# A change to a kernel

A Trainium2 kernel in raw Bass. Each change is traced through the code before it is run; then its result is given, and at the end why.

## The inputs

From the reference program:

~~~python
kernel_name = 'mk_prb_d1_jaxref_r8_ec2a3d'
~~~

The reference program's inputs, by name, type and shape:

~~~text
L0_attn_x: float32 [32, 256, 128]
L0_attn_w_down_q: float32 [64, 128]
L0_attn_w_down_kv: float32 [64, 128]
L0_attn_w_up_q: float32 [1024, 64]
L0_attn_w_up_k: float32 [1024, 64]
L0_attn_w_up_v: float32 [1024, 64]
L0_attn_w_out: float32 [128, 1024]
L0_attn_ln_scale: float32 [128]
L0_attn_ln_bias: float32 [128]
L0_ffn_W_fc: float32 [512, 128]
L0_ffn_W_proj: float32 [128, 512]
~~~

## The kernel

This version passes the check below.

~~~python
from contextlib import ExitStack
import numpy as np
import concourse.bass as bass
from concourse import mybir
F32 = mybir.dt.float32
F32R = mybir.dt.float32r
ALU = mybir.AluOpType
ACT = mybir.ActivationFunctionType
AXIS_X = mybir.AxisListType.X
B, S, D = 32, 256, 128
H, DH, L = 16, 64, 64
F = 512
P = 128
TT = S // P
PAIRS = H // 2
STEPS = B * PAIRS
UNROLL = 2
BODY = UNROLL * PAIRS
FC = F // P
LN_EPS = 1e-5
BETA, THRESHOLD, NUM_STEPS = 0.9, 1.0, 5
HEAD = 2
def done(n):
    return n + 1 + HEAD
def beyond(n, end):
    return isinstance(n, int) and n >= end
def build(nc, x, wup, wdown2, wkv_t, wv, wo_t, ln_cols, wfc_t, wproj_t, rope, ident, out):
    ctx = ExitStack()
    with ctx:
        def sb(name, shape, dt=F32):
            return ctx.enter_context(nc.sbuf_tensor(name, shape, dt))
        def pb(name, shape):
            return ctx.enter_context(nc.psum_tensor(name, shape, F32))
        def sem(name):
            return ctx.enter_context(nc.semaphore(name))
        wup_raw = sb("wup_raw", [P, 2, H * DH])
        wup_hi = sb("wup_hi", [P, 2, H * DH], F32R)
        wup_lo = sb("wup_lo", [P, 2, H * DH], F32R)
        wdown_sb = sb("wdown_sb", [P, 2, 2 * L])
        wkv_sb = sb("wkv_sb", [P, L])
        wv_sb = sb("wv_sb", [P, PAIRS, L])
        wo_sb = sb("wo_sb", [P, PAIRS, D])
        wvo_sb = sb("wvo_sb", [P, PAIRS, D])
        ln_sb = sb("ln_sb", [P, 2])
        wfc_sb = sb("wfc_sb", [P, F])
        wproj_sb = sb("wproj_sb", [P, FC, D])
        rope_sb = sb("rope_sb", [P, 2, 2, S])
        ident_sb = sb("ident_sb", [P, P])
        minus_half = sb("minus_half", [P, TT])
        x_sb = sb("x_sb", [P, 2, TT, D])
        xn_sb = sb("xn_sb", [P, 2, TT, D])
        z_sb = sb("z_sb", [P, TT, D])
        stats = sb("stats", [P, 2, TT, 6])
        moments = sb("moments", [P, 2, TT, 2])
        var_eps = sb("var_eps", [P, 2, TT])
        rstd = sb("rstd", [P, 2, TT])
        h_t = sb("h_t", [P, S])
        xn_t = sb("xn_t", [P, S])
        latent = sb("latent", [P, 2, 2, S], F32R)
        ckv = sb("ckv", [P, 2, TT, L])
        relu_sb = sb("relu_sb", [P, FC, S])
        hidden = sb("hidden", [P, FC, S])
        neg_y = sb("neg_y", [P, 2, TT * D])
        mem_t = sb("mem_t", [P, TT * D])
        mem = sb("mem", [P, 2, TT * D])
        spikes = sb("spikes", [P, 2, TT * D])
        acc = sb("acc", [P, TT * D])
        out_sb = sb("out_sb", [P, 2, TT, D])
        cos_sin = sb("cos_sin", [P, 2, 2, 2, S])
        sin_sw = sb("sin_sw", [P, 2, 2, S])
        qk = sb("qk", [P, 2, 2, S])
        qk_hi = sb("qk_hi", [P, 2, 2, S], F32R)
        qk_lo = sb("qk_lo", [P, 2, 2, S], F32R)
        neg_max = sb("neg_max", [P, 2, 2, TT])
        den = sb("den", [P, 2, 2, TT])
        rden = sb("rden", [P, 2, 2, TT])
        prob = sb("prob", [P, 2, 2, TT, S])
        prob_t = sb("prob_t", [P, 2, 2, TT, S])
        u_t = sb("u_t", [P, PAIRS, S])
        ps_qk = [pb(f"ps_qk{i}", [P, 2, S]) for i in range(2)]
        ps_s = [pb(f"ps_s{h}", [P, TT, S]) for h in range(2)]
        ps_t = [pb(f"ps_t{h}", [P, TT, S]) for h in range(2)]
        ps_u = pb("ps_u", [P, 512])
        ps_m = pb("ps_m", [P, 512])
        w_loaded = sem("w_loaded")
        x_loaded = [sem(f"x_loaded{i}") for i in range(2)]
        stored = [sem(f"stored{i}") for i in range(2)]
        setup_dve = sem("setup_dve")
        setup_pool = sem("setup_pool")
        setup_pe = sem("setup_pe")
        dve_waited, pool_waited = sem("dve_waited"), sem("pool_waited")
        up_ready = sem("up_ready")
        rot_ready = sem("rot_ready")
        swapped = [sem(f"swapped{i}") for i in range(2)]
        rope_done = sem("rope_done")
        hi_ready, lo_ready = sem("hi_ready"), sem("lo_ready")
        s_ready = [sem(f"s_ready{h}") for h in range(2)]
        max_ready = [sem(f"max_ready{h}") for h in range(2)]
        exp_done = [sem(f"exp_done{h}") for h in range(2)]
        rden_ready = [sem(f"rden_ready{h}") for h in range(2)]
        p_norm = [sem(f"p_norm{h}") for h in range(2)]
        t_ready = [sem(f"t_ready{h}") for h in range(2)]
        pt_ready = [sem(f"pt_ready{h}") for h in range(2)]
        u_ready = sem("u_ready")
        u_evac = sem("u_evac")
        stats1, aggr1 = sem("stats1"), sem("aggr1")
        eps1, rstd1 = sem("eps1"), sem("rstd1")
        xn_ready = sem("xn_ready")
        stats2, aggr2 = sem("stats2"), sem("aggr2")
        eps2, rstd2 = sem("eps2"), sem("rstd2")
        z_ready = sem("z_ready")
        tr_ready, tr_evac = sem("tr_ready"), sem("tr_evac")
        cc_ready = sem("cc_ready")
        latent_hi, latent_split = sem("latent_hi"), sem("latent_split")
        ckv_mm, ckv_ready = sem("ckv_mm"), sem("ckv_ready")
        fc_ready, relu_done, sq_done = sem("fc_ready"), sem("relu_done"), sem("sq_done")
        y_ready, ny_ready = sem("y_ready"), sem("ny_ready")
        res_ready = sem("res_ready")
        lif = sem("lif")
        out_ready, final_done = sem("out_ready"), sem("final_done")
        LIF_OPS = 3 * NUM_STEPS - 1
        by_engine = {
            "pe": [up_ready, *s_ready, *t_ready, u_ready, tr_ready, cc_ready, ckv_mm, fc_ready, y_ready,
                   out_ready],
            "dve": [rot_ready, *max_ready, *rden_ready, p_norm[0], stats1, aggr1, xn_ready, stats2, aggr2,
                    z_ready, latent_hi, latent_split, lif, final_done],
            "act": [hi_ready, *exp_done, p_norm[1], *pt_ready, u_evac, tr_evac, ckv_ready, relu_done, ny_ready],
            "pool": [rope_done, lo_ready, eps1, rstd1, eps2, rstd2, sq_done, res_ready],
        }
        def start_counters(eng, who):
            for s in by_engine[who]:
                eng.sem_inc(s, HEAD)
        loads = [
            (ln_sb[:, :], ln_cols), (ident_sb[:, :], ident),
            (wdown_sb[:, :, :], wdown2), (wkv_sb[:, :], wkv_t),
            (wup_raw[0:L, :, :], wup), (wup_raw[L:P, :, :], wup),
            (rope_sb[:, :, :, :], rope),
            (wv_sb[:, :, :], wv), (wo_sb[:, :, :], wo_t),
            (wfc_sb[:, :], wfc_t), (wproj_sb[:, :, :], wproj_t),
        ]
        W_ALL = 16 * len(loads)
        x_v = x.rearrange("b (t p) d -> b p t d", p=P)
        out_v = out.rearrange("b (t p) d -> b p t d", p=P)
        block = ctx.enter_context(nc.Block())
        def run(eng, prologue, body):
            prologue()
            with eng.Fori(0, B // UNROLL - 1) as i:
                body(i)
            body(B // UNROLL - 1)
        @block.sync
        def _(sp):
            def load_x(n, par):
                sp.dma_start(x_sb[:, par, :, :], x_v[n]).then_inc(x_loaded[par], 16)
            def exchange(g, s):
                par = s % 2
                sp.wait_ge(rot_ready, done(g))
                for odd in range(2):
                    sp.dma_start(sin_sw[1 - odd::2, par, :, :], cos_sin[odd::2, par, 1, :, :])\
                        .then_inc(swapped[par], 16)
            def prologue():
                load_x(0, 0)
                load_x(1, 1)
                for dst, src in loads:
                    sp.dma_start(dst, src).then_inc(w_loaded, 16)
                for g in range(4):
                    exchange(g, g)
            def body(i):
                for s in range(BODY):
                    g, b0, p = i * BODY + s, s // PAIRS, s % PAIRS
                    b = i * UNROLL + b0
                    if not beyond(g + 4, STEPS):
                        exchange(g + 4, s + 4)
                    if p == 0 and not beyond(b + 2, B):
                        sp.wait_ge(res_ready, done(b))
                        load_x(b + 2, b0)
                    if p == PAIRS - 1:
                        sp.wait_ge(final_done, done(b))
                        sp.dma_start(out_v[b], out_sb[:, b0, :, :]).then_inc(stored[b0], 16)
            run(sp, prologue, body)
            for par in range(2):
                sp.wait_ge(stored[par], 16 * (B // 2) + 16)
        @block.tensor
        def _(pe):
            def project(g, s):
                if s % PAIRS == 0:
                    pe.wait_ge(latent_split, done(batch_of(s)))
                pe.wait_ge(rot_ready, done(g - 2))
                cols = slice((s % PAIRS) * P, (s % PAIRS + 1) * P)
                for which in range(2):
                    bank, rhs = ps_qk[s % 2][:, which, :], latent[:, (s // PAIRS) % 2, which, :]
                    nc.tensor.matmul(bank, wup_hi[:, which, cols], rhs, start=True, stop=False)
                    last = nc.tensor.matmul(bank, wup_lo[:, which, cols], rhs, start=False, stop=True)
                last.then_inc(up_ready, 1)
            def scores(g, s, h):
                if h == 0:
                    pe.wait_ge(lo_ready, done(g))
                pe.wait_ge(exp_done[h], done(g - 1))
                rows, par = slice(h * DH, (h + 1) * DH), s % 2
                parts = ((qk_lo, qk_hi), (qk_hi, qk_lo), (qk_hi, qk_hi))
                for t in range(TT):
                    for n, (q, k) in enumerate(parts):
                        last = nc.tensor.matmul(ps_s[h][:, t, :], q[rows, par, 0, t * P:(t + 1) * P],
                                                k[rows, par, 1, :], start=(n == 0), stop=(n == len(parts) - 1))
                last.then_inc(s_ready[h], 1)
            def transpose_probs(g, s, h):
                pe.wait_ge(p_norm[h], done(g))
                pe.wait_ge(pt_ready[h], done(g - 1))
                for kt in range(TT):
                    for t in range(TT):
                        last = nc.tensor.transpose(ps_t[h][:, kt, t * P:(t + 1) * P],
                                                   prob[:, s % 2, h, t, kt * P:(kt + 1) * P], ident_sb[:, :])
                last.then_inc(t_ready[h], 1)
            def weigh_latents(g, s):
                for h in range(2):
                    pe.wait_ge(pt_ready[h], done(g))
                pe.wait_ge(u_evac, done(g - 1))
                if s % PAIRS == 0:
                    pe.wait_ge(ckv_ready, done(batch_of(s)))
                for kt in range(TT):
                    for h in range(2):
                        last = nc.tensor.matmul(ps_u[h * L:(h + 1) * L, 0:S], ckv[:, (s // PAIRS) % 2, kt, :],
                                                prob_t[:, s % 2, h, kt, :], start=(kt == 0), stop=(kt == TT - 1))
                last.then_inc(u_ready, 1)
            def transpose_inputs(n, par):
                pe.wait_ge(z_ready, done(n))
                pe.wait_ge(final_done, done(n - 2))
                for src, at in ((z_sb[:, :, :], 0), (xn_sb[:, par, :, :], S)):
                    for t in range(TT):
                        last = nc.tensor.transpose(ps_m[:, at + t * P:at + (t + 1) * P], src[:, t, :], ident_sb[:, :])
                last.then_inc(tr_ready, 1)
            def latents(n):
                pe.wait_ge(tr_evac, done(n))
                for which in range(2):
                    last = nc.tensor.matmul(ps_m[:, which * S:(which + 1) * S], wdown_sb[:, which, :], h_t[:, :],
                                            start=True, stop=True)
                last.then_inc(cc_ready, 1)
            def latents_by_token(n):
                pe.wait_ge(latent_split, done(n))
                for t in range(TT):
                    last = nc.tensor.matmul(ps_m[:, t * L:(t + 1) * L], h_t[:, t * P:(t + 1) * P], wkv_sb[:, :],
                                            start=True, stop=True)
                last.then_inc(ckv_mm, 1)
            def ffn_in(n, half):
                if half == 0:
                    pe.wait_ge(ckv_ready, done(n))
                else:
                    pe.wait_ge(relu_done, done(2 * n))
                for j in range(2):
                    c = 2 * half + j
                    last = nc.tensor.matmul(ps_m[:, j * S:(j + 1) * S], wfc_sb[:, c * P:(c + 1) * P], xn_t[:, :],
                                            start=True, stop=True)
                last.then_inc(fc_ready, 1)
            def ffn_out(n):
                pe.wait_ge(sq_done, done(2 * n + 1))
                for t in range(TT):
                    for c in range(FC):
                        last = nc.tensor.matmul(ps_m[:, t * D:(t + 1) * D], hidden[:, c, t * P:(t + 1) * P],
                                                wproj_sb[:, c, :], start=(c == 0), stop=(c == FC - 1))
                last.then_inc(y_ready, 1)
            def attention_out(b, g):
                pe.wait_ge(u_evac, done(g))
                if not beyond(b + 1, B):
                    pe.wait_ge(ny_ready, done(b + 1))
                for t in range(TT):
                    for pair in range(PAIRS):
                        last = nc.tensor.matmul(ps_m[:, t * D:(t + 1) * D], u_t[:, pair, t * P:(t + 1) * P],
                                                wvo_sb[:, pair, :], start=(pair == 0), stop=(pair == PAIRS - 1))
                last.then_inc(out_ready, 1)
            def extras(b, g, b0, p):
                n, par = b + 1, (b0 + 1) % 2
                if p == PAIRS - 1:
                    attention_out(b, g)
                if beyond(n, B):
                    return
                if p == 0:
                    transpose_inputs(n, par)
                elif p == 1:
                    latents(n)
                elif p == 2:
                    latents_by_token(n)
                elif p in (3, 4):
                    ffn_in(n, p - 3)
                elif p == 6:
                    ffn_out(n)
            def prologue():
                start_counters(pe, "pe")
                pe.wait_ge(w_loaded, W_ALL)
                for half in range(2):
                    for j in range(PAIRS // 2):
                        pair = half * PAIRS // 2 + j
                        for h in range(2):
                            rows = slice(h * DH, (h + 1) * DH)
                            last = nc.tensor.matmul((ps_u, ps_m)[half][h * L:(h + 1) * L, j * D:(j + 1) * D],
                                                    wv_sb[rows, pair, :], wo_sb[rows, pair, :],
                                                    start=True, stop=True)
                last.then_inc(setup_pe, 1)
                pe.wait_ge(setup_dve, 3)
                transpose_inputs(0, 0)
                latents(0)
                latents_by_token(0)
                project(0, 0)
                project(1, 1)
                ffn_in(0, 0)
                ffn_in(0, 1)
                project(2, 2)
                project(3, 3)
                scores(0, 0, 0)
                scores(0, 0, 1)
                ffn_out(0)
                for h in range(2):
                    scores(1, 1, h)
                    transpose_probs(0, 0, h)
            def body(i):
                for s in range(BODY):
                    g, b0, p = i * BODY + s, s // PAIRS, s % PAIRS
                    weigh_latents(g, s)
                    for h in range(2):
                        if not beyond(g + 2, STEPS):
                            scores(g + 2, s + 2, h)
                        if not beyond(g + 1, STEPS):
                            transpose_probs(g + 1, s + 1, h)
                        if h == 0:
                            if not beyond(g + 4, STEPS):
                                project(g + 4, s + 4)
                            extras(i * UNROLL + b0, g, b0, p)
            batch_base = {}
            def batch_of(s):
                return batch_base["i"] * UNROLL + s // PAIRS
            def with_base(f):
                def g(i):
                    batch_base["i"] = i
                    f(i)
                return g
            batch_base["i"] = 0
            run(pe, prologue, with_base(body))
        @block.scalar
        def _(act):
            def exponentials(g, s, h):
                act.wait_ge(max_ready[h], done(g))
                act.wait_ge(t_ready[h], done(g - 2))
                for t in range(TT):
                    last = nc.scalar.activation(prob[:, s % 2, h, t, :], ps_s[h][:, t, :], ACT.Exp,
                                                bias=neg_max[:, s % 2, h, t:t + 1],
                                                accum_out=den[:, s % 2, h, t:t + 1])
                last.then_inc(exp_done[h], 1)
            def copy_transposed(g, s, h):
                act.wait_ge(t_ready[h], done(g))
                act.wait_ge(u_ready, done(g - 2))
                nc.scalar.copy(prob_t[:, s % 2, h, :, :], ps_t[h][:, :, :]).then_inc(pt_ready[h], 1)
            def leading(g, s):
                act.wait_ge(rope_done, done(g))
                act.wait_ge(s_ready[1], done(g - 2))
                nc.scalar.copy(qk_hi[:, s % 2, :, :], qk[:, s % 2, :, :]).then_inc(hi_ready, 1)
            def divide_b(g, s):
                act.wait_ge(rden_ready[1], done(g))
                for t in range(TT):
                    last = nc.scalar.activation(prob[:, s % 2, 1, t, :], prob[:, s % 2, 1, t, :], ACT.Copy,
                                                scale=rden[:, s % 2, 1, t:t + 1])
                last.then_inc(p_norm[1], 1)
            def copy_u(g, s):
                act.wait_ge(u_ready, done(g))
                if s % PAIRS == 0:
                    act.wait_ge(out_ready, done(batch_base["i"] * UNROLL + s // PAIRS - 1))
                nc.scalar.copy(u_t[:, s % PAIRS, :], ps_u[:, 0:S]).then_inc(u_evac, 1)
            def copy_inputs(n):
                act.wait_ge(tr_ready, done(n))
                act.wait_ge(w_loaded, W_ALL)
                nc.scalar.activation(h_t[:, :], ps_m[:, 0:S], ACT.Identity, bias=ln_sb[:, 1:2], scale=ln_sb[:, 0:1])
                nc.scalar.copy(xn_t[:, :], ps_m[:, S:2 * S]).then_inc(tr_evac, 1)
            def copy_latents(n, par):
                act.wait_ge(ckv_mm, done(n))
                nc.scalar.copy(ckv[:, par, :, :], ps_m[:, 0:TT * L].rearrange("p (t l) -> p t l", t=TT))\
                    .then_inc(ckv_ready, 1)
            def relu(n, half):
                act.wait_ge(fc_ready, done(2 * n + half))
                nc.scalar.activation(relu_sb[:, 2 * half:2 * half + 2, :],
                                     ps_m[:, :].rearrange("p (c s) -> p c s", c=2), ACT.Relu).then_inc(relu_done, 1)
            def negate_y(n, par):
                act.wait_ge(y_ready, done(n))
                nc.scalar.mul(neg_y[:, par, :], ps_m[:, 0:TT * D], -1.0).then_inc(ny_ready, 1)
            def prologue():
                start_counters(act, "act")
                copy_inputs(0)
                copy_latents(0, 0)
                relu(0, 0)
                relu(0, 1)
                leading(0, 0)
                exponentials(0, 0, 0)
                exponentials(0, 0, 1)
                divide_b(0, 0)
                leading(1, 1)
                negate_y(0, 0)
                exponentials(1, 1, 0)
                copy_transposed(0, 0, 0)
                exponentials(1, 1, 1)
                copy_transposed(0, 0, 1)
                divide_b(1, 1)
                leading(2, 2)
            def body(i):
                for s in range(BODY):
                    g, b0, p = i * BODY + s, s // PAIRS, s % PAIRS
                    n, par = i * UNROLL + b0 + 1, (b0 + 1) % 2
                    for h in range(2):
                        if not beyond(g + 2, STEPS):
                            exponentials(g + 2, s + 2, h)
                        if not beyond(g + 1, STEPS):
                            copy_transposed(g + 1, s + 1, h)
                        if h == 0 and not beyond(n, B):
                            if p == 0:
                                copy_inputs(n)
                            elif p == 2:
                                copy_latents(n, par)
                            elif p in (3, 4):
                                relu(n, p - 3)
                            elif p == 6:
                                negate_y(n, par)
                        if h == 0:
                            copy_u(g, s)
                    if not beyond(g + 2, STEPS):
                        divide_b(g + 2, s + 2)
                    if not beyond(g + 3, STEPS):
                        leading(g + 3, s + 3)
            batch_base = {"i": 0}
            def with_base(i):
                batch_base["i"] = i
                body(i)
            run(act, prologue, with_base)
        @block.vector
        def _(dve):
            def rotate(g, s):
                dve.wait_ge(up_ready, done(g))
                dve.wait_ge(rope_done, done(g - 2))
                for which in range(2):
                    last = nc.vector.tensor_tensor(
                        cos_sin[:, s % 2, :, which, :],
                        ps_qk[s % 2][:, which, :].unsqueeze(1).to_broadcast([P, 2, S]),
                        rope_sb[:, which, :, :], ALU.mult)
                last.then_inc(rot_ready, 1)
            def row_max(g, s, h):
                dve.wait_ge(s_ready[h], done(g))
                dve.wait_ge(exp_done[h], done(g - 2))
                nc.vector.tensor_reduce(neg_max[:, s % 2, h, :], ps_s[h][:, :, :], AXIS_X, ALU.max,
                                        negate=True).then_inc(max_ready[h], 1)
            def reciprocals(g, s, h):
                dve.wait_ge(exp_done[h], done(g))
                dve.wait_ge(p_norm[h], done(g - 2))
                nc.vector.reciprocal(rden[:, s % 2, h, :], den[:, s % 2, h, :]).then_inc(rden_ready[h], 1)
            def divide_a(g, s):
                dve.wait_ge(rden_ready[0], done(g))
                for t in range(TT):
                    last = nc.vector.tensor_scalar(prob[:, s % 2, 0, t, :], prob[:, s % 2, 0, t, :],
                                                   rden[:, s % 2, 0, t:t + 1], None, ALU.mult)
                last.then_inc(p_norm[0], 1)
            def moments_of(n, par, which):
                src, st, ag = ((x_sb, stats1, aggr1), (xn_sb, stats2, aggr2))[which]
                if which == 0:
                    dve.wait_ge(x_loaded[par], 16 * (n // 2 if isinstance(n, int) else batch_base["i"] + 1) + 16)
                    dve.wait_ge(aggr1, done(n - 1))
                else:
                    dve.wait_ge(xn_ready, done(n))
                    dve.wait_ge(aggr2, done(n - 1))
                for t in range(TT):
                    last = nc.vector.bn_stats(stats[:, which, t, :], src[:, par, t, :])
                last.then_inc(st, 1)
                dve.wait_ge(st, done(n))
                dve.wait_ge((xn_ready, z_ready)[which], done(n - 1))
                dve.sem_inc(dve_waited, 1)
                for t in range(TT):
                    last = nc.vector.bn_aggr(moments[:, which, t, :], stats[:, which, t, :])
                last.then_inc(ag, 1)
            def normalise(n, par, which):
                if which == 0:
                    dve.wait_ge(rstd1, done(n))
                    dve.wait_ge(res_ready, done(n - 2))
                    dve.wait_ge(tr_ready, done(n - 2))
                    src, dst, ready = x_sb[:, par, :, :], xn_sb[:, par, :, :], xn_ready
                else:
                    dve.wait_ge(rstd2, done(n))
                    dve.wait_ge(tr_ready, done(n - 1))
                    src, dst, ready = xn_sb[:, par, :, :], z_sb[:, :, :], z_ready
                for t in range(TT):
                    last = nc.vector.tensor_scalar(dst[:, t, :], src[:, t, :], moments[:, which, t, 0:1],
                                                   rstd[:, which, t:t + 1], ALU.subtract, ALU.mult)
                last.then_inc(ready, 1)
            def split_latents(n, par):
                dve.wait_ge(cc_ready, done(n))
                both = ps_m[:, :].rearrange("p (w s) -> p w s", w=2)
                nc.vector.tensor_copy(latent[:, par, :, :], both).then_inc(latent_hi, 1)
                dve.wait_ge(latent_hi, done(n))
                low = latent[L:P, par, :, :]
                nc.vector.tensor_tensor(low, both[L:P, :, :], low.bitcast(F32), ALU.subtract)\
                    .then_inc(latent_split, 1)
            def integrate(b, par, k):
                if k == 0:
                    dve.wait_ge(ny_ready, done(b))
                dve.wait_ge(lif, done(b * LIF_OPS + k - 1))
                ny = neg_y[:, par, :]
                step, op = (k + 2) // 3, (k + 2) % 3
                m_old = ny if step == 1 else mem[:, (step - 1) % 2, :]
                if k == 0:
                    ins = nc.vector.tensor_scalar(spikes[:, 0, :], ny, -THRESHOLD, None, ALU.is_lt)
                elif k == LIF_OPS - 1:
                    dve.wait_ge(res_ready, done(b))
                    ins = nc.vector.scalar_tensor_tensor(acc[:, :], spikes[:, (NUM_STEPS - 1) % 2, :],
                                                         1.0 / NUM_STEPS, acc[:, :], ALU.mult, ALU.add)
                elif op == 0:
                    ins = nc.vector.scalar_tensor_tensor(mem_t[:, :], m_old, BETA, ny, ALU.mult, ALU.add)
                elif op == 1:
                    ins = nc.vector.scalar_tensor_tensor(mem[:, step % 2, :], m_old, -THRESHOLD, mem_t[:, :],
                                                         ALU.is_lt, ALU.add)
                else:
                    ins = nc.vector.scalar_tensor_tensor(spikes[:, step % 2, :], mem[:, step % 2, :], -THRESHOLD,
                                                         spikes[:, (step - 1) % 2, :], ALU.is_lt, ALU.add)
                ins.then_inc(lif, 1)
            def finish(b, par):
                dve.wait_ge(out_ready, done(b))
                dve.wait_ge(lif, done(b * LIF_OPS + LIF_OPS - 1))
                dve.wait_ge(stored[par], 16 * (batch_base["i"] + 1))
                nc.vector.tensor_tensor(out_sb[:, par, :, :].rearrange("p t d -> p (t d)"), ps_m[:, 0:TT * D],
                                        acc[:, :], ALU.add).then_inc(final_done, 1)
            def prologue():
                start_counters(dve, "dve")
                for par in range(2):
                    dve.sem_inc(stored[par], 16)
                for n in range(2):
                    for which in range(2):
                        moments_of(n, n, which)
                        normalise(n, n, which)
                        if n == 0 and which == 1:
                            dve.wait_ge(w_loaded, W_ALL)
                            nc.vector.tensor_copy(wup_hi[:, :, :], wup_raw[:, :, :]).then_inc(setup_dve, 1)
                            dve.wait_ge(setup_pe, 1)
                            nc.vector.tensor_copy(wvo_sb[:, 0:PAIRS // 2, :],
                                                  ps_u[:, :].rearrange("p (j d) -> p j d", d=D))
                            nc.vector.tensor_copy(wvo_sb[:, PAIRS // 2:PAIRS, :],
                                                  ps_m[:, :].rearrange("p (j d) -> p j d", d=D)).then_inc(setup_dve, 1)
                            dve.wait_ge(setup_dve, 2)
                            nc.vector.tensor_tensor(wup_lo[:, :, :], wup_raw[:, :, :],
                                                    wup_hi[:, :, :].bitcast(F32), ALU.subtract)\
                                .then_inc(setup_dve, 1)
                            split_latents(0, 0)
                            rotate(0, 0)
                rotate(1, 1)
                rotate(2, 2)
                rotate(3, 3)
                for g in range(2):
                    row_max(g, g, 0)
                    row_max(g, g, 1)
                    reciprocals(g, g, 0)
                    divide_a(g, g)
                    reciprocals(g, g, 1)
            LIF_AT = [(0, 3), (3, 4), (4, 7), (7, 10), (10, 11), (11, 12), (12, 14), (14, 14)]
            assert LIF_AT[-1][1] == LIF_OPS
            def body(i):
                for s in range(BODY):
                    g, b0, p = i * BODY + s, s // PAIRS, s % PAIRS
                    b = i * UNROLL + b0
                    if not beyond(g + 2, STEPS):
                        row_max(g + 2, s + 2, 0)
                    if not beyond(g + 4, STEPS):
                        rotate(g + 4, s + 4)
                    if not beyond(g + 2, STEPS):
                        reciprocals(g + 2, s + 2, 0)
                        divide_a(g + 2, s + 2)
                    if p == 1 and not beyond(b + 1, B):
                        split_latents(b + 1, (b0 + 1) % 2)
                    if p == PAIRS - 1:
                        finish(b, b0)
                    if not beyond(g + 2, STEPS):
                        row_max(g + 2, s + 2, 1)
                        reciprocals(g + 2, s + 2, 1)
                    for k in range(*LIF_AT[p]):
                        integrate(b, b0, k)
                    if not beyond(b + 2, B):
                        if p == 4:
                            moments_of(b + 2, b0, 0)
                        elif p == 5:
                            normalise(b + 2, b0, 0)
                            moments_of(b + 2, b0, 1)
                        elif p == 6:
                            normalise(b + 2, b0, 1)
            batch_base = {"i": 0}
            def with_base(i):
                batch_base["i"] = i
                body(i)
            run(dve, prologue, with_base)
        @block.gpsimd
        def _(pool):
            def add_rotated(g, s):
                pool.wait_ge(swapped[s % 2], (batch_base["i"] * (BODY // 2) + s // 2 + 1) * 32)
                pool.wait_ge(lo_ready, done(g - 2))
                nc.gpsimd.tensor_tensor(qk[:, s % 2, :, :], cos_sin[:, s % 2, 0, :, :], sin_sw[:, s % 2, :, :],
                                        ALU.add).then_inc(rope_done, 1)
            def rest(g, s):
                pool.wait_ge(hi_ready, done(g))
                pool.wait_ge(s_ready[1], done(g - 2))
                nc.gpsimd.tensor_tensor(qk_lo[:, s % 2, :, :], qk[:, s % 2, :, :],
                                        qk_hi[:, s % 2, :, :].bitcast(F32), ALU.subtract).then_inc(lo_ready, 1)
            def inverse_std(n, which):
                ag, eps, rs = ((aggr1, eps1, rstd1), (aggr2, eps2, rstd2))[which]
                pool.wait_ge(ag, done(n))
                pool.wait_ge(rs, done(n - 1))
                pool.sem_inc(pool_waited, 1)
                nc.gpsimd.tensor_scalar(var_eps[:, which, :], moments[:, which, :, 1], LN_EPS, None, ALU.add)\
                    .then_inc(eps, 1)
                pool.wait_ge(eps, done(n))
                pool.wait_ge((xn_ready, z_ready)[which], done(n - 1))
                nc.gpsimd.tensor_tensor(rstd[:, which, :], var_eps[:, which, :], minus_half[:, :], ALU.pow)\
                    .then_inc(rs, 1)
            def residual(b, par):
                pool.wait_ge(final_done, done(b - 1))
                pool.wait_ge(xn_ready, done(b))
                nc.gpsimd.tensor_tensor(acc[:, :], x_sb[:, par, :, :].rearrange("p t d -> p (t d)"),
                                        xn_sb[:, par, :, :].rearrange("p t d -> p (t d)"), ALU.add)\
                    .then_inc(res_ready, 1)
            def square(n, half):
                pool.wait_ge(relu_done, done(2 * n + half))
                c = slice(2 * half, 2 * half + 2)
                nc.gpsimd.tensor_tensor(hidden[:, c, :], relu_sb[:, c, :], relu_sb[:, c, :], ALU.mult)\
                    .then_inc(sq_done, 1)
            def prologue():
                start_counters(pool, "pool")
                nc.gpsimd.memset(minus_half[:, :], -0.5).then_inc(setup_pool, 1)
                pool.wait_ge(setup_pool, 1)
                inverse_std(0, 0)
                inverse_std(0, 1)
                square(0, 0)
                square(0, 1)
                add_rotated(0, 0)
                rest(0, 0)
                inverse_std(1, 0)
                inverse_std(1, 1)
                for g in (1, 2):
                    add_rotated(g, g)
                    rest(g, g)
            def body(i):
                for s in range(BODY):
                    g, b0, p = i * BODY + s, s // PAIRS, s % PAIRS
                    b = i * UNROLL + b0
                    if p == 0:
                        residual(b, b0)
                    if not beyond(g + 3, STEPS):
                        add_rotated(g + 3, s + 3)
                    if not beyond(b + 2, B):
                        if p == 4:
                            inverse_std(b + 2, 0)
                        elif p == 5:
                            inverse_std(b + 2, 1)
                    if not beyond(b + 1, B) and p in (3, 4):
                        square(b + 1, p - 3)
                    if not beyond(g + 3, STEPS):
                        rest(g + 3, s + 3)
            batch_base = {"i": 0}
            def with_base(i):
                batch_base["i"] = i
                body(i)
            run(pool, prologue, with_base)
def rope_tables():
    base = 10000.0
    inv_freq = 1.0 / base ** (np.arange(0, DH, 2, dtype=np.float32) / DH)
    freqs = np.outer(np.arange(S, dtype=np.float32), inv_freq)
    cos = np.concatenate([np.cos(freqs), np.cos(freqs)], -1)[:, ::2]
    sin = np.concatenate([np.sin(freqs), np.sin(freqs)], -1)[:, ::2]
    d = np.arange(P) % DH
    sign = np.where(d % 2 == 0, -1.0, 1.0).astype(np.float32)[:, None]
    one = np.stack([cos[:, d // 2].T, sin[:, d // 2].T * -sign], 1).astype(np.float32)
    scale = np.float32(1.0 / np.sqrt(DH))
    return np.ascontiguousarray(np.stack([one * scale, one], 1))
def kernel(**inputs):
    import concourse.bacc as _bacc
    from concourse.bass_utils import run_bass_kernel_spmd as _run
    a = {k.replace("L0_", ""): np.asarray(v) for k, v in inputs.items()}
    dq, dkv = a["attn_w_down_q"].T, a["attn_w_down_kv"].T
    arrays = {
        "x": a["attn_x"],
        "wup": np.stack([a["attn_w_up_q"].T, a["attn_w_up_k"].T], 1),
        "wdown2": np.stack([np.concatenate([dq, dq], 1), np.concatenate([dkv, dkv], 1)], 1),
        "wkv_t": dkv,
        "wv": a["attn_w_up_v"].reshape(PAIRS, P, L).transpose(1, 0, 2),
        "wo_t": a["attn_w_out"].T.reshape(PAIRS, P, D).transpose(1, 0, 2),
        "ln_cols": np.stack([a["attn_ln_scale"], a["attn_ln_bias"]], 1),
        "wfc_t": a["ffn_W_fc"].T,
        "wproj_t": a["ffn_W_proj"].T.reshape(FC, P, D).transpose(1, 0, 2),
        "rope": rope_tables(),
        "ident": np.eye(P, dtype=np.float32),
    }
    nc = _bacc.Bacc("TRN2", target_bir_lowering=False, num_devices=1)
    ins, args = {}, []
    for name, v in arrays.items():
        v = np.ascontiguousarray(v)
        ins[f"in_{name}"] = v
        args.append(nc.dram_tensor(f"in_{name}", v.shape, mybir.dt.from_np(v.dtype), kind="ExternalInput").ap())
    args.append(nc.dram_tensor("out", (B, S, D), F32, kind="ExternalOutput").ap())
    build(nc, *args)
    r = _run(nc, [ins], core_ids=[0])
    return r.results[0]["out"]
~~~

## The check

Each version is built for the chip and then run in the instruction-level simulator with its race detector on. The run must end, and the outputs must be finite and agree with the reference within bounds. A version can fail by a data race, a semaphore race, a deadlock, NaN or inf, wrong values, a read of memory that it has not written, or a refusal by the build. The simulator fills memory that was never written with NaN and refuses most reads of bytes that still belong to an earlier tile.

## Change 1, to the kernel above

~~~diff
--- before.py
+++ after.py
@@ -162,14 +162,14 @@
                 load_x(1, 1)
                 for dst, src in loads:
                     sp.dma_start(dst, src).then_inc(w_loaded, 16)
-                for g in range(4):
+                for g in range(5):
                     exchange(g, g)
             def body(i):
                 for s in range(BODY):
                     g, b0, p = i * BODY + s, s // PAIRS, s % PAIRS
                     b = i * UNROLL + b0
-                    if not beyond(g + 4, STEPS):
-                        exchange(g + 4, s + 4)
+                    if not beyond(g + 5, STEPS):
+                        exchange(g + 5, s + 5)
                     if p == 0 and not beyond(b + 2, B):
                         sp.wait_ge(res_ready, done(b))
                         load_x(b + 2, b0)
@@ -304,6 +304,7 @@
                 ffn_in(0, 1)
                 project(2, 2)
                 project(3, 3)
+                project(4, 4)
                 scores(0, 0, 0)
                 scores(0, 0, 1)
                 ffn_out(0)
@@ -320,8 +321,8 @@
                         if not beyond(g + 1, STEPS):
                             transpose_probs(g + 1, s + 1, h)
                         if h == 0:
-                            if not beyond(g + 4, STEPS):
-                                project(g + 4, s + 4)
+                            if not beyond(g + 5, STEPS):
+                                project(g + 5, s + 5)
                             extras(i * UNROLL + b0, g, b0, p)
             batch_base = {}
             def batch_of(s):
@@ -400,6 +401,8 @@
                 for s in range(BODY):
                     g, b0, p = i * BODY + s, s // PAIRS, s % PAIRS
                     n, par = i * UNROLL + b0 + 1, (b0 + 1) % 2
+                    if not beyond(g + 3, STEPS):
+                        leading(g + 3, s + 3)
                     for h in range(2):
                         if not beyond(g + 2, STEPS):
                             exponentials(g + 2, s + 2, h)
@@ -418,8 +421,6 @@
                             copy_u(g, s)
                     if not beyond(g + 2, STEPS):
                         divide_b(g + 2, s + 2)
-                    if not beyond(g + 3, STEPS):
-                        leading(g + 3, s + 3)
             batch_base = {"i": 0}
             def with_base(i):
                 batch_base["i"] = i
@@ -543,6 +544,7 @@
                 rotate(1, 1)
                 rotate(2, 2)
                 rotate(3, 3)
+                rotate(4, 4)
                 for g in range(2):
                     row_max(g, g, 0)
                     row_max(g, g, 1)
@@ -557,8 +559,8 @@
                     b = i * UNROLL + b0
                     if not beyond(g + 2, STEPS):
                         row_max(g + 2, s + 2, 0)
-                    if not beyond(g + 4, STEPS):
-                        rotate(g + 4, s + 4)
+                    if not beyond(g + 5, STEPS):
+                        rotate(g + 5, s + 5)
                     if not beyond(g + 2, STEPS):
                         reciprocals(g + 2, s + 2, 0)
                         divide_a(g + 2, s + 2)
@@ -568,9 +570,10 @@
                         finish(b, b0)
                     if not beyond(g + 2, STEPS):
                         row_max(g + 2, s + 2, 1)
-                        reciprocals(g + 2, s + 2, 1)
                     for k in range(*LIF_AT[p]):
                         integrate(b, b0, k)
+                    if not beyond(g + 2, STEPS):
+                        reciprocals(g + 2, s + 2, 1)
                     if not beyond(b + 2, B):
                         if p == 4:
                             moments_of(b + 2, b0, 0)
@@ -633,6 +636,7 @@
                 for g in (1, 2):
                     add_rotated(g, g)
                     rest(g, g)
+                add_rotated(3, 3)
             def body(i):
                 for s in range(BODY):
                     g, b0, p = i * BODY + s, s // PAIRS, s % PAIRS
@@ -640,7 +644,7 @@
                     if p == 0:
                         residual(b, b0)
                     if not beyond(g + 3, STEPS):
-                        add_rotated(g + 3, s + 3)
+                        rest(g + 3, s + 3)
                     if not beyond(b + 2, B):
                         if p == 4:
                             inverse_std(b + 2, 0)
@@ -648,8 +652,8 @@
                             inverse_std(b + 2, 1)
                     if not beyond(b + 1, B) and p in (3, 4):
                         square(b + 1, p - 3)
-                    if not beyond(g + 3, STEPS):
-                        rest(g + 3, s + 3)
+                    if not beyond(g + 4, STEPS):
+                        add_rotated(g + 4, s + 4)
             batch_base = {"i": 0}
             def with_base(i):
                 batch_base["i"] = i
~~~

### Trace

1. The diff, hunk by hunk.
 - SP prologue: `for g in range(5)` adds `exchange(4, 4)`; the body issues `exchange(g + 5, s + 5)`. Touches `rot_ready`, `swapped[0/1]`, `cos_sin`, `sin_sw`.
 - PE prologue: adds `project(4, 4)` before `scores(0, 0, 0)`. Touches `ps_qk[0]`, `latent`, `rot_ready`, `up_ready`.
 - PE body: `project(g + 5, s + 5)`.
 - ACT body: `leading(g + 3, s + 3)` moves from the end of a step to its start. Touches `qk_hi`, `rope_done`, `s_ready[1]`, `hi_ready`.
 - DVE prologue: adds `rotate(4, 4)` before the first `row_max`. Touches `cos_sin[:, 0]`, `up_ready`, `rope_done`, `rot_ready`.
 - DVE body: `rotate(g + 5, s + 5)`; `reciprocals(.., 1)` moves after the `integrate` loop.
 - Pool prologue: adds `add_rotated(3, 3)` after the loop over (1, 2).
 - Pool body: `rest(g + 3)` first, `add_rotated(g + 4)` last.

2. SP prologue. `exchange(4, 4)` waits `rot_ready >= done(4)` = 7, so five rotations past HEAD. The DMAs read `cos_sin[:, 0, 1]` and write `sin_sw[:, 0]`, whose previous reader is `add_rotated(2)`. Does anything hold the write until that read ends? `rotate(4)` itself waits `rope_done, done(2)`, and `rot_ready` at 7 follows it, so the chain covers the slot.

3. PE prologue. `project(4, 4)`: 4 % 8 is not 0, so no latent wait. It waits `rot_ready >= done(2)` = 5, three rotations: 0, 1, 2. On DVE these stand before `rotate(3)`. `rotate(2)` needs `up_ready >= 5` (projects 0 to 2) and `rope_done >= done(0)` = 3. The bank `ps_qk[0]` was last read by `rotate(2)`, so the overwrite is ordered and project 4 can run.

4. DVE prologue, the added `rotate(4, 4)`. Its first wait is `dve.wait_ge(up_ready, done(g))`, value 7, met by project 4. Its second is `dve.wait_ge(rope_done, done(g - 2))`, done(2) = 5. The counter starts at 2, so three increments are needed: `add_rotated` 0, 1 and 2. Can Pool give the third before DVE passes this point?

5. Pool prologue in order: `add_rotated(0, 0)`, `rest(0, 0)`, the two `inverse_std(1, ..)`, then `add_rotated(1)`, `rest(1)`, `add_rotated(2)`, `rest(2)`, and the new `add_rotated(3)`. `add_rotated(2)` therefore stands behind `rest(1)`. That call has `pool.wait_ge(hi_ready, done(g))`, done(1) = 4: two increments, from `leading(0)` and `leading(1)`. Its other wait, `s_ready[1] >= done(-1)` = 2, is met by HEAD.

6. ACT prologue in order: `leading(0, 0)`, `exponentials(0, 0, 0)`, `exponentials(0, 0, 1)`, `divide_b(0, 0)`, `leading(1, 1)`. The diff moves `leading` only in the body, so this order stands. `leading(1, 1)` is behind `exponentials(0, 0, 0)`, which has `act.wait_ge(max_ready[h], done(g))`, value 3: one increment past HEAD, given by `row_max(0, 0, 0)`.

7. `row_max(0, 0, 0)` is on DVE in `for g in range(2)`, after `rotate(4, 4)`. The circle is: DVE at `rotate(4)` needs `rope_done` 5; Pool stands at `rest(1)` with `rope_done` at 4, needing `hi_ready` 4; ACT stands at `exponentials(0, 0, 0)` with `hi_ready` at 3, needing `max_ready[0]` 3; that needs DVE past `rotate(4)`. Is there another incrementer of any of the three? `by_engine` places `rope_done` on Pool, `hi_ready` on ACT and `max_ready` on DVE; beyond HEAD each is raised once per call, in `add_rotated`, `leading` and `row_max`. No other line raises them.

8. Does the previous last rotation meet the same circle? `rotate(3)` needs `rope_done >= done(1)` = 4, so `add_rotated` 0 and 1. These need `rest(0)`, which needs `leading(0)`, ahead of all exponentials on ACT, and which needs only `rope_done` 3 and HEAD of `s_ready[1]`. So rotation 3 runs, and the fifth is the first to reach round the circle. Could the hardware take a later DVE instruction past the blocked one? The Trainium skill's tensor engine page states that ACT and DVE are strict FIFO and that only PE reorders, by pulling weight loads ahead. So `row_max` cannot pass.

9. Could the Pool side slip past `rest(1)`? The wait is an explicit `pool.wait_ge` in the same instruction stream before `add_rotated(2)`; the sequencer reads in order. The two `inverse_std(1, ..)` ahead of it need `aggr1`, `aggr2`, `xn_ready` and `z_ready` from DVE, in `moments_of(1, ..)` and `normalise(1, ..)`, which stand before `rotate(1, 1)`. `normalise(1, 1, 1)` needs `tr_ready >= done(0)` from PE, given early. Pool does reach `rest(1)` and stays there.

10. Body hunks briefly. `rotate(g + 5)` at step g needs `rope_done` of g + 3, given by Pool at the end of step g - 1, itself fed by `rotate(g + 3)` and `lo_ready` of g + 1; no circle there. `leading(g + 3)` at the head of a step needs `s_ready[1]` of g + 1, produced by PE in step g - 1. `rest(g + 3)` then follows it, and `add_rotated(g + 4)` waits `lo_ready, done(g + 2)`, already passed on Pool.

11. The remaining moves. `project(g + 5)` at s = 3 reaches index 8 and waits `latent_split` of the next batch, split on DVE at p = 1; the projection comes two steps later. `reciprocals(.., 1)` after `integrate` only delays `rden_ready[1]`; `integrate` at its last k waits `res_ready`, given by Pool at p = 0, independent of it. No operand shape or engine changes anywhere.

12. Weighing. The body hunks show no fault in steps 10 and 11, but execution never reaches them. The circle of step 7 depends on fixed program order in three in-order streams and on exact counter values, so it closes on every schedule. No data is misread before it; PE, SP and the rest simply wait. The forecast is a run that stops in the prologue with DVE, Pool and ACT waiting on one another.

Verdict before the run: it deadlocks (chance of passing: 2 in 100).

### Result

The version deadlocked.

~~~text
DeadlockException: Deadlock detected!
simulate(): machine quiescent with 7 timeline(s) still parked — deadlock:
  Core 0: PL waits for ACT, ACT waits for DVE, DVE waits for PL.
  The program has branches, so an instruction said to be still to come may never run.
  Core 0: PL is stuck at I-3706 (EventSemaphore, just before kernel.py:600): hi_ready (Sem115) is 3 and must be >= 4. ACT I-1821 (TensorCopy, kernel.py:354) would add 1, but comes 9 instructions after I-1809, where ACT is stuck; 30 more instructions would add to it.
  Core 0: ACT is stuck at I-1809 (EventSemaphore, just before kernel.py:343): max_ready0 (Sem119) is 2 and must be >= 3. DVE I-2731 (TensorReduce, kernel.py:443) would add 1, but comes 3 instructions after I-2727, where DVE is stuck; 31 more instructions would add to it.
  Core 0: DVE is stuck at I-2727 (TensorTensor, kernel.py:435): rope_done (Sem114) is 4 and must be >= 5. PL I-3710 (TensorTensor, kernel.py:595) would add 1, but comes 3 instructions after I-3706, where PL is stuck; 29 more instructions would add to it.
  Core 0: PE is stuck at I-343 (EventSemaphore, just before kernel.py:202): lo_ready (Sem116) is 3 and must be >= 4. PL I-3707 (TensorTensor, kernel.py:600) would add 1, but comes 1 instruction after I-3706, where PL is stuck; 30 more instructions would add to it.
  Core 0: SP is stuck at I-78 (DMACopy, kernel.py:158): rot_ready (Sem111) is 6 and must be >= 7. DVE I-2728 (TensorTensor, kernel.py:435) would add 1, but comes 1 instruction after I-2727, where DVE is stuck; 27 more instructions would add to it.
~~~

## Trying a fix

Step 7 found this circle: DVE lacks `rope_done` 5, PL `hi_ready` 4 and ACT `max_ready0` 3. One repair is to put `rotate(4, 4)` behind what `leading(1, 1)` needs in this ACT order, including `reciprocals(0, 0, 1)`; the place after the prologue loop keeps the added depth.

~~~diff
--- before.py
+++ after.py
@@ -545,5 +545,4 @@
                 rotate(2, 2)
                 rotate(3, 3)
-                rotate(4, 4)
                 for g in range(2):
                     row_max(g, g, 0)
@@ -552,4 +551,5 @@
                     divide_a(g, g)
                     reciprocals(g, g, 1)
+                rotate(4, 4)
             LIF_AT = [(0, 3), (3, 4), (4, 7), (7, 10), (10, 11), (11, 12), (12, 14), (14, 14)]
             assert LIF_AT[-1][1] == LIF_OPS
~~~

Both `row_max` rounds now run first, so ACT reaches `leading(1, 1)`, Pool passes `rest(1)` and `add_rotated(2)` brings `rope_done` to 5. SP and PE already hold the matching fifth calls, and `rotate(5)` still follows in step 0. The risk is a second circle in the body, where `leading(g + 3)` now stands first; its `rope_done` comes from Pool's previous step, so none is expected. Chance of passing: 93 in 100.

The patched version passed the check.

The run confirms in the simulator that moving `rotate(4, 4)` ends the deadlock and that the body hunks complete; the patched version was not run on a chip. It cures the fault. It gives up the fifth rotation's place ahead of the `row_max` calls of pairs 0 and 1, but keeps the deeper pipeline. By the code, the end of the loop's first round, after `reciprocals(0, 0, 1)`, would also do; no run tested that, or any hunk alone.

## Why change 1 failed

The rule comes from the code: each wait in the circle asks for `done(n)` = n + 3, which is n + 1 calls past `HEAD`, and each engine's stream meets its waits in order, so a wait must not need work that stands behind it in its own stream, through other engines included. The passing kernel was protected because its DVE prologue stopped at `rotate(3, 3)`, whose waits do not depend on any `row_max`.

A chip would hang too (not run): the Trainium skill's hang guide names unsatisfiable semaphore waits as a cause.

The trace in hindsight. The forecast was right, and step 7 decided it. Step 9 is false in a side detail: it places "`xn_ready` and `z_ready`" for the two `inverse_std(1, ..)` calls in `moments_of(1, ..)` and `normalise(1, ..)`. Their own waits on these two are `done(n - 1)` = done(0) = 3, given by `normalise(0, 0, 0)` and `normalise(0, 0, 1)`. Its conclusion stands, since the message shows Pool stuck before `rest(1, 1)`. The failing run never left the prologue, so it settles nothing about steps 10 and 11; the patched version, which keeps those body hunks, bears out for the simulator that they close no circle.

To carry over. When a prologue pipeline is deepened by one step, follow the new call's wait through every engine's prologue order and check that no needed increment stands behind work that itself waits on a later instruction of the waiting engine.
